# Staging the converted adjacency rows in a DRAM scratch tensor instead of an SBUF buffer, ahead of the DMA transposes

A Trainium2 kernel in raw Bass, reviewed for correctness before it was run.

## The reference

~~~python
import numpy as np
import jax
import jax.numpy as jnp
def _softmax(x, axis=-1):
    return jax.nn.softmax(x, axis=axis)
def _gelu(x):
    return jax.nn.gelu(x, approximate=True)
def _silu(x):
    return jax.nn.silu(x)
def _sigmoid(x):
    return jax.nn.sigmoid(x)
def _layernorm(x, axis=-1, eps=1e-5):
    m = jnp.mean(x, axis=axis, keepdims=True)
    v = jnp.var(x, axis=axis, keepdims=True)
    return (x - m) / jnp.sqrt(v + eps)
def _scatter_add(tgt, idx, src, axis=0):
    return tgt.at[idx].add(src)
def _segment_sum(src, seg, n):
    return jax.ops.segment_sum(src, seg, n)
kernel_name = 'mk_adj_preln_d2_adj_256_64c5e9'
def setup_inputs(seed: int = 0):
    np.random.seed(seed)
    _w = jnp.asarray
    def _rec_inputs():
        import jax
        import jax.numpy as jnp
        _gk = jax.random.key(seed)
        x = -0.0002928 + 1 * jax.random.normal(jax.random.fold_in(_gk, 1), (8, 2048, 256), jnp.float32)
        _w = (1.0 + jnp.arange(2048, dtype=jnp.float32)) ** -0.5
        _w = _w / _w.mean()
        _pij = jnp.clip(0.00195312 * _w[:, None] * _w[None, :], 0.0, 1.0)
        _a = jax.random.uniform(jax.random.fold_in(_gk, 2), (8, 2048, 2048)) < _pij
        adj = _a.astype(jnp.int32)
        return x, adj
    x, adj = _rec_inputs()
    def _L0_gnn_setup():
        import jax, jax.numpy as jnp
        import numpy as np
        NEG_INF = -1000000000.0
        LEAKY_SLOPE = 0.2
        key = jax.random.key(seed)
        k1, k2, k3, k4, k5 = jax.random.split(key, 5)
        B, N, F_in, F_out = (8, 2048, 256, 256)
        x = jax.random.normal(k1, (B, N, F_in), dtype=jnp.float32)
        adj = jax.random.randint(k2, (B, N, N), 0, 2, dtype=jnp.int32)
        W = jax.random.normal(k3, (F_out, F_in), dtype=jnp.float32) * 0.05
        a_src = jax.random.normal(k4, (F_out,), dtype=jnp.float32) * 0.05
        a_dst = jax.random.normal(k5, (F_out,), dtype=jnp.float32) * 0.05
        return {'x': x, 'adj': adj, 'W': W, 'a_src': a_src, 'a_dst': a_dst}
    _L0_gnn_all = _L0_gnn_setup()
    _L0_gnn_in = {k: v for k, v in _L0_gnn_all.items() if k in ('W', 'a_src', 'a_dst', )}
    del _L0_gnn_all
    def _L1_gnn_setup():
        import jax, jax.numpy as jnp
        import numpy as np
        NEG_INF = -9000000000000000.0
        ALPHA = 0.2
        key = jax.random.key(seed)
        k1, k2, k3, k4 = jax.random.split(key, 4)
        B, N, C_IN, C_OUT, H = (8, 2048, 256, 256, 4)
        node_feats = jax.random.normal(k1, (B, N, C_IN), dtype=jnp.float32)
        adj_matrix = jax.random.randint(k2, (B, N, N), 0, 2, dtype=jnp.int32)
        eye = jnp.eye(N, dtype=jnp.int32)[None]
        adj_matrix = jnp.maximum(adj_matrix, eye)
        W = jax.random.normal(k3, (C_OUT, C_IN), dtype=jnp.float32) * (1.414 / np.sqrt(C_IN))
        b = jnp.zeros((C_OUT,), dtype=jnp.float32)
        a = jax.random.normal(k4, (H, 2 * (C_OUT // H)), dtype=jnp.float32) * 0.1
        return {'node_feats': node_feats, 'adj_matrix': adj_matrix, 'W': W, 'b': b, 'a': a}
    _L1_gnn_all = _L1_gnn_setup()
    _L1_gnn_in = {k: v for k, v in _L1_gnn_all.items() if k in ('W', 'b', 'a', )}
    del _L1_gnn_all
    return {
        "x": x,
        "adj": adj,
        "L0_gnn_W": _L0_gnn_in["W"],
        "L0_gnn_a_src": _L0_gnn_in["a_src"],
        "L0_gnn_a_dst": _L0_gnn_in["a_dst"],
        "L1_gnn_W": _L1_gnn_in["W"],
        "L1_gnn_b": _L1_gnn_in["b"],
        "L1_gnn_a": _L1_gnn_in["a"],
    }
def reference(x, adj, L0_gnn_W, L0_gnn_a_src, L0_gnn_a_dst, L1_gnn_W, L1_gnn_b, L1_gnn_a):
    import jax
    import jax.numpy as jnp
    def _L0_gnn_ref(x, adj, W, a_src, a_dst):
        import jax, jax.numpy as jnp
        import numpy as np
        NEG_INF = -1000000000.0
        LEAKY_SLOPE = 0.2
        h = jnp.einsum('bnf,of->bno', x, W)
        s_src = h @ a_src
        s_dst = h @ a_dst
        e = s_src[:, :, None] + s_dst[:, None, :]
        e = jax.nn.leaky_relu(e, negative_slope=LEAKY_SLOPE)
        e = jnp.where(adj == 0, jnp.float32(NEG_INF), e)
        alpha = jax.nn.softmax(e, axis=-1)
        h_prime = jnp.einsum('bij,bjo->bio', alpha, h)
        return h_prime
    def _L1_gnn_ref(node_feats, adj_matrix, W, b, a):
        import jax, jax.numpy as jnp
        import numpy as np
        NEG_INF = -9000000000000000.0
        ALPHA = 0.2
        B, N, _ = node_feats.shape
        H, two_c = a.shape
        c = two_c // 2
        f = (jnp.einsum('bni,oi->bno', node_feats, W) + b).reshape(B, N, H, c)
        a_src, a_dst = (a[:, :c], a[:, c:])
        s_src = jnp.einsum('bnhc,hc->bnh', f, a_src)
        s_dst = jnp.einsum('bnhc,hc->bnh', f, a_dst)
        logits = jax.nn.leaky_relu(s_src[:, :, None, :] + s_dst[:, None, :, :], ALPHA)
        logits = jnp.where(adj_matrix[..., None] == 1, logits, NEG_INF)
        probs = jax.nn.softmax(logits, axis=2)
        out = jnp.einsum('bijh,bjhc->bihc', probs, f)
        return out.reshape(B, N, H * c)
    h = jnp.maximum(_layernorm(x, axis=-1), 0.0)
    x = x + _L0_gnn_ref(h, adj, L0_gnn_W, L0_gnn_a_src, L0_gnn_a_dst)
    h = jnp.maximum(_layernorm(x, axis=-1), 0.0)
    x = x + _L1_gnn_ref(h, adj, L1_gnn_W, L1_gnn_b, L1_gnn_a)
    return x
_drawn_inputs = setup_inputs
def setup_inputs(seed=0):
    import zlib
    import numpy as np
    out = dict(_drawn_inputs(seed))
    spreads = {'L1_gnn_b': (0.0, 0.1)}
    factors = {}
    for name, (base, spread) in spreads.items():
        noise = np.random.default_rng([zlib.crc32(name.encode()), seed]).standard_normal(out[name].shape)
        drawn = base * np.exp(spread * noise) if base else spread * noise
        out[name] = jnp.asarray(drawn.astype(out[name].dtype))
    for name, factor in factors.items():
        out[name] = (out[name] * factor).astype(out[name].dtype)
    return out
~~~

## The kernel before

This version passed the check below.

Parts that the change does not touch are left out, as marked.

~~~python
import concourse.bass as bass
from concourse import mybir
from contextlib import ExitStack
def gat_two_layers(nc: bass.Bass, x_in: bass.AP, adj: bass.AP, W0: bass.AP, a0_src: bass.AP, a0_dst: bass.AP,
                   W1: bass.AP, b1: bass.AP, a1: bass.AP, out: bass.AP):
    fp32, bf16, fp16 = mybir.dt.float32, mybir.dt.bfloat16, mybir.dt.float16
    u8, i8, u32, fp8 = mybir.dt.uint8, mybir.dt.int8, mybir.dt.uint32, mybir.dt.float8e4
    ALU, ACT, AX = mybir.AluOpType, mybir.ActivationFunctionType, mybir.AxisListType
    B, N, F = x_in.shape
    P = 128
    KC = F // P
    NJ = N // P
    CH = 4
    NC = NJ // CH
    CI = CH * P
    H = a1.shape[0]
    C = F // H
    E0 = F + 2
    EH = C + 2
    E1 = H * EH
    HEADS = (1, H)
    COLS = (E0, E1)
    RING = 4
    JG = 4
    G = NJ // JG
    HG = H * G
    BRING = 4
    CRING = 2
    AB_GROUPS = [0, 1]
    B_GROUPS = [0, 1, 4, 7, 10, 13]
    LEAD = 4
    CF = C + 1
    NS, NN = 3 * CF, 2 * CF
    ROWS = CH
    LOW = 2.0 ** 11
    LEAKY = 0.2
    EPS = 1e-5
    TINY = 1.2e-38
    CHUNKS = B * NC
    UNITS = P // NJ
    XSLOTS = 2 * NC
    MSLOTS = NC + 2
    def order(do_a, do_b, do_l):
        events = []
        for h in range(H):
            last = h == H - 1
            a = [("A", G * h + i) for i in range(G)] if do_a else [None] * G
            g = [("G", h, i) for i in range(G)] if do_b else [None] * G
            load = [("L", 2, h)] if do_l else []
            ea = [("EA",)] if do_a and last else []
            x1 = [("X1", 0)] if do_a and do_b and last else []
            eb = [("EB", h)] if do_b else []
            if not last:
                events += [a[0], a[1], g[0], g[1], a[2]] + load + [g[2], a[3], g[3]] + eb
            else:
                events += [a[0], a[1], a[2], a[3]] + ea + [g[0], g[1]] + load
                events += [g[2], g[3]] + x1 + eb
        return [e for e in events if e]
    def compared(kind):
        vec = {"A": [], "AB": AB_GROUPS, "B": B_GROUPS}[kind]
        return vec, [i for i in range(HG) if i not in vec]
    def vector_order(kind, events):
        work = [e for e in events if e[0] in ("A", "G", "X1")]
        own = compared(kind)[0]
        out_order = []
        for i, e in enumerate(work):
            nxt = work[i + 1] if i + 1 < len(work) else None
            if e[0] == "A":
                if nxt and nxt[0] == "G" and G * nxt[1] + nxt[2] not in own:
                    out_order += [("N", nxt[1], nxt[2]), e, ("S", nxt[1], nxt[2])]
                else:
                    out_order += [e]
            elif e[0] == "X1":
                out_order += [e]
            elif ("N", e[1], e[2]) not in out_order:
                out_order += [("C0", e[1], e[2])] if G * e[1] + e[2] in own else []
                out_order += [("N", e[1], e[2]), ("S", e[1], e[2])]
            if e[0] == "G" and e[1:] == (1, 0):
                out_order += [("MEAN",)]
        return out_order
    step_a = order(1, 0, 1)
    STEP_A_FIRST, STEP_A, STEP_A_END = step_a, step_a[:4] + [("X1", 1)] + step_a[4:], [("X1", 0)]
    STEP_AB, STEP_AB_NO_LOAD, STEP_B = order(1, 1, 1), order(1, 1, 0), order(0, 1, 0)
    NR = CRING
    ctx = ExitStack()
    with ctx:
        def sb(name, shape, dt=fp32):
            return ctx.enter_context(nc.sbuf_tensor(name, shape, dt))
        def pb(name, shape, dt=fp32):
            return ctx.enter_context(nc.psum_tensor(name, shape, dt))
        def sem(name):
            return ctx.enter_context(nc.semaphore(name))
        AT_TILES = max(BRING * 2 * JG * CI, NJ * E1 * 4)
        AT_C = AT_TILES + RING * CI * 4
        AT_NUMA = AT_C + CRING * JG * CI
        AT_NUMS = AT_NUMA + CH * (F + 1) * 4
        AT_NUMN = AT_NUMS + CH * NS * 4
        shared = sb("shared", [P, AT_NUMN + CH * NN * 4], u8)
        def part(at, size, dt):
            return shared[:, at:at + size].bitcast(dt)
        bits = part(0, BRING * 2 * JG * CI, fp8).rearrange("p (r t j i) -> p r t j i", r=BRING, t=2, j=JG // 2)
        tiles = part(AT_TILES, RING * CI * 4, fp32).rearrange("p (r i) -> p r i", r=RING)
        cmp = part(AT_C, CRING * JG * CI, i8).rearrange("p (r j i) -> p r j i", r=CRING, j=JG // 2)
        numA = part(AT_NUMA, CH * (F + 1) * 4, fp32).rearrange("p (k e) -> p k e", k=CH)
        numS = part(AT_NUMS, CH * NS * 4, fp32).rearrange("p (k e) -> p k e", k=CH)
        numN = part(AT_NUMN, CH * NN * 4, fp32).rearrange("p (k e) -> p k e", k=CH)
        S1 = part(0, NJ * E1 * 4, fp32).rearrange("p (j e) -> p j e", j=NJ)
        yT = part(AT_TILES, 2 * KC * CI * 4, fp32).rearrange("p (s k i) -> p s k i", s=2, k=KC)
        y = part(AT_C, 2 * CH * F * 4, fp32).rearrange("p (s k f) -> p s k f", s=2, k=CH)
        Wn = part(AT_TILES, 2 * KC * F * 4, fp32).rearrange("p (l k f) -> p l k f", l=2, k=KC)
        split = part(AT_NUMS, CH * H * CF * 4, fp32).rearrange("p (j e) -> p j e", e=CF)
        squares = part(AT_NUMS, KC * F * 4, fp32).rearrange("p (k f) -> p k f", k=KC)
        assert AT_C + 2 * CH * F * 4 <= AT_NUMS
        assert 2 * CI <= E1 * 4
        c0 = sb("c0", [P, JG // 2, 2 * CI], u8)
        mask = sb("mask", [P, MSLOTS, NJ // 2, 2 * CI], u8)
        xb = sb("xb", [P, XSLOTS, CH, F])
        S0 = sb("S0", [P, NJ, E0])
        Sw = sb("Sw", [P, NJ, H, 3, CF], bf16)
        Sv = sb("Sv", [P, NJ, H, 2, CF], fp16)
        Rb = sb("Rb", [P, H + 1, CI])
        adj_rows = sb("adj_rows", [P, ROWS, N], fp8)
        WT = [sb("WT0", [P, KC, E0]), sb("WT1", [P, KC, E1])]
        a_cols = sb("a_cols", [P, KC, 2 + 2 * H])
        b_col = sb("b_col", [P, KC])
        bias = sb("bias", [P, E1])
        ident = sb("ident", [P, P])
        mean_h = [sb("mean_h0", [P, E0]), sb("mean_h1", [P, E1])]
        ysum = sb("ysum", [P, 2, KC, NC])
        ysums = sb("ysums", [P, KC])
        stats = sb("stats", [P, 3, CH, 6])
        mv = sb("mv", [P, 3, CH, 2])
        var_eps = sb("var_eps", [P, 3, CH])
        neg_mean = sb("neg_mean", [P, 3, CH])
        half = sb("half", [P, CH])
        minus_half = sb("minus_half", [P, CH])
        minus_one = sb("minus_one", [P, CH])
        alone_now = sb("alone_now", [P, CH])
        rstd = sb("rstd", [P, 2, NC, CH])
        shift = sb("shift", [P, 2, NC, CH])
        w_norm = sb("w_norm", [P, KC])
        b_abs = sb("b_abs", [P, KC])
        f_bound = sb("f_bound", [P, KC])
        scale = sb("scale", [P, H])
        scale_inv = sb("scale_inv", [P, H])
        d_part = [sb("d_part0", [P, 1]), sb("d_part1", [P, H])]
        d_max = [sb("d_max0", [P, 1]), sb("d_max1", [P, H])]
        dd = [sb("dd0", [P, NJ, 1]), sb("dd1", [P, NJ, H])]
        ss = [sb("ss0", [P, NJ, 1]), sb("ss1", [P, NJ, H])]
        w = [sb("w0", [P, NJ, 1]), sb("w1", [P, NJ, H])]
        v = [sb("v0", [P, NJ, 1]), sb("v1", [P, NJ, H])]
        wv = sb("wv", [P, NJ, H])
        R = sb("R", [P, UNITS, NJ])
        R_rows = sb("R_rows", [UNITS * NJ, P])
        Rs = sb("Rs", [P, NJ, H])
        alone = sb("alone", [P, NC, CH])
        denA = sb("denA", [P, CH])
        denB = sb("denB", [P, CH])
        R_dram = nc.dram_tensor("R_dram", [B, UNITS, N], fp32, kind="Internal").ap()
        accA = pb("accA", [P, CH, 512])
        accB = pb("accB", [P, 3, 512])
        misc_ps = pb("misc_ps", [P, 512])
        S_AT = ((0, 0), (0, NS), (1, 0), (2, 0))
        N_AT = ((1, NS), (1, NS + NN), (2, NS), (2, NS + NN))
        def sums(kind, h):
            return accA if kind == "B" and h % 2 == 0 else accB
        names = """w_loaded consts prep_t prep_e bound setup x_loaded0 x_loaded1 x_loaded2 x_loaded3 adj0 adj1 adj2 adj3
            mask_in0 mask_in1 mask_in2 mask_in3
            stats_done0 stats_done1 mv_ready0 mv_ready1 ve_ready0 ve_ready1 rstd_ready0 rstd_ready1
            norm_ready0 norm_ready1 y_ready yt_turned yt_ready feat_done feat_moved0 feat_moved1
            chain exp_ready scaled hv_ready ones_ready s_made s_chain n_made n_high n_rest sw_ready sv_ready
            misc_done misc_used tile_ready tile_free c_ready c0_ready n_ready bits_ready bits_free
            a_moved a_den a_rec a_sum x1_ready mean_added b_moved b_sum b_den x2_ready
            out_done rows_out rb_in0 rb_in1 rb_in2 rb_in3 rb_in4 passed""".split()
        S = {n: sem(n) for n in names}
        x_loaded = [S[f"x_loaded{t}"] for t in range(NC)]
        adj_loaded = [S[f"adj{r}"] for r in range(ROWS)]
        mask_in = [S[f"mask_in{r}"] for r in range(ROWS)]
        rb_in = [S[f"rb_in{u}"] for u in range(H + 1)]
        def of_pair(w, first, count):
            return slice(2 * first + w, 2 * (first + count), 2)
        def heads_view(L, col):
            if L == 0:
                return S0[:, :, F + col:F + col + 1]
            return S1.rearrange("p j (h e) -> p j h e", h=H)[:, :, :, C + col]
        def layer_index(ph, L):
            return 2 * ph if L == 0 else 2 * ph - 1
        def compares_before(kind, n):
            if kind == "B":
                first = NC * (B - 1)
                return [len(ab) * first + len(b) * (n - (NC + first))
                        for ab, b in zip(compared("AB"), compared("B"))]
            return [len(ab) * (n - NC) for ab in compared("AB")]
        def misc_before_layer(kind, ph, L):
            if kind == "A":
                return 0
            return 6 * ph - 3 + (3 if L == 0 else 0)
        def compared_before(kind, n, h):
            own, theirs = [sum(i < G * h + G for i in part_) for part_ in compared(kind)[::-1]]
            before = compares_before(kind, n)
            return before[1] + own, before[0] + theirs
        def wait(eng, s, value):
            if not isinstance(value, int) or value > 0:
                eng.wait_ge(s, value)
        def wait_alone(eng, s, value):
            wait(eng, s, value)
            eng.sem_inc(S["passed"], 1)
        def phases_written_out(eng, features, steps, first_chunk):
            features("A", 0)
            first_chunk()
            steps("A", STEP_A_FIRST, 0, 0)
            for c in range(1, NC):
                steps("A", STEP_A, 0, c)
            steps("A", STEP_A_END, 0, NC - 1)
            for ph in range(1, B):
                features("AB", ph)
                for c in range(NC):
                    steps("AB", STEP_AB if ph < B - 1 or c < NC - 2 else STEP_AB_NO_LOAD, ph, c)
            features("B", B)
            for c in range(NC):
                steps("B", STEP_B, B, c)
        def phases(eng, features, steps, first_chunk=lambda: None):
            features("A", 0)
            first_chunk()
            steps("A", STEP_A_FIRST, 0, 0)
            with eng.Fori(1, NC) as c:
                steps("A", STEP_A, 0, c)
            steps("A", STEP_A_END, 0, NC - 1)
            with eng.Fori(1, B - 1) as ph:
                features("AB", ph)
                with eng.Fori(0, NC - 1) as c:
                    steps("AB", STEP_AB, ph, c)
                steps("AB", STEP_AB, ph, NC - 1)
            features("AB", B - 1)
            with eng.Fori(0, NC - 2) as c:
                steps("AB", STEP_AB, B - 1, c)
            steps("AB", STEP_AB_NO_LOAD, B - 1, NC - 2)
            steps("AB", STEP_AB_NO_LOAD, B - 1, NC - 1)
            features("B", B)
            with eng.Fori(0, NC) as c:
                steps("B", STEP_B, B, c)
        block = ctx.enter_context(nc.Block())
        @block.sync
        def _(sp):
            def load_x(m, t):
                return sp.dma_start(xb[:, m % XSLOTS, :, :].rearrange("p (t w) f -> p t (w f)", w=2),
                                    x_rows[m, :, :, :]).then_inc(x_loaded[t], 16)
            def turn_mask(q):
                for r in range(CH):
                    sp.wait_ge(adj_loaded[r], 16 * q + 16)
                    sp.dma_start_transpose(mask[:, q % MSLOTS, :, :].bitcast(bf16)[:, :, r * P:(r + 1) * P],
                                           adj_rows[:, r, :].bitcast(bf16)).then_inc(mask_in[r], 16)
            x_rows = x_in.rearrange("b (c t p w) f -> (b c) p t (w f)", t=CH // 2, p=P, w=2)
            out_rows = out.rearrange("b (c t p w) f -> (b c) p t (w f)", t=CH // 2, p=P, w=2)
            for L, Wd in enumerate((W0, W1)):
                sp.dma_start(Wn[:, L, :, :], Wd.rearrange("(k p) f -> p k f", p=P)).then_inc(S["w_loaded"], 16)
            sp.wait_ge(S["consts"], 1)
            with nc.allow_non_contiguous_dma("small vectors, once"):
                for col, a in enumerate((a0_dst, a0_src)):
                    sp.dma_start(a_cols[:, :, col], a.rearrange("(k p) -> p k", p=P)).then_inc(S["w_loaded"], 16)
                sp.dma_start(b_col[:, :], b1.rearrange("(k p) -> p k", p=P)).then_inc(S["w_loaded"], 16)
                for h in range(H):
                    p0, k = h * C % P, h * C // P
                    for which in range(2):
                        sp.dma_start(a_cols[p0:p0 + C, k, 2 + 2 * h + which],
                                     a1[h, (1 - which) * C:(2 - which) * C]).then_inc(S["w_loaded"], 16)
            sp.dma_start(bias[:, :].rearrange("p (h e) -> p h e", h=H)[:, :, 0:C],
                         b1.rearrange("(h c) -> h c", h=H).partition_broadcast(P)).then_inc(S["w_loaded"], 16)
            for m in range(XSLOTS):
                if m >= NC:
                    sp.wait_ge(x_loaded[m - NC], 16)
                load_x(m, m % NC)
            def store(m):
                sp.wait_ge(S["x2_ready"], H * m + (H + 1))
                sp.dma_start(out_rows[m, :, :, :],
                             xb[:, m % XSLOTS, :, :].rearrange("p (t w) f -> p t (w f)", w=2)).then_inc(S["out_done"], 16)
                sp.wait_ge(S["out_done"], 16 * m + 16)
            def store_rows(kind, ph, L):
                i, units = layer_index(ph, L), slice(H, H + 1) if L == 0 else slice(0, H)
                sp.wait_ge(S["misc_used"], misc_before_layer(kind, ph, L) + 3)
                sp.dma_start(R_dram[ph - L, units, :].rearrange("u (j p) -> (u j) p", p=P),
                             R_rows[units.start * NJ:units.stop * NJ, :]).then_inc(S["rows_out"], 16)
                sp.wait_ge(S["rows_out"], 16 * i + 16)
            def load_rb(b, c, u):
                sp.dma_start(Rb[:, u, :], R_dram[b, u, c * CI:(c + 1) * CI].partition_broadcast(P)).then_inc(rb_in[u], 16)
            def step(kind, ph, c):
                n = NC * ph + c
                if kind != "A" and c + 1 < NC:
                    for h in range(H):
                        on_act, on_dve = compared_before(kind, n, h)
                        sp.wait_ge(S["c_ready"], on_act)
                        sp.wait_ge(S["c0_ready"], on_dve)
                        load_rb(ph - 1, c + 1, h)
                        if h == H - 2 and kind != "B":
                            sp.wait_ge(S["tile_ready"], NJ * n + NJ)
                            load_rb(ph, c + 1, H)
                elif c + 1 < NC:
                    sp.wait_ge(S["tile_ready"], NJ * n + NJ)
                    load_rb(ph, c + 1, H)
                m = n - NC
                if kind != "A":
                    store(m)
                    if m + XSLOTS < CHUNKS:
                        load_x(m + XSLOTS, c)
                if m + MSLOTS < CHUNKS:
                    turn_mask(m + MSLOTS)
            turn_mask(0)
            for ph in range(B + 1):
                kind = "A" if ph == 0 else "AB" if ph < B else "B"
                if kind != "A":
                    store_rows(kind, ph, 1)
                    for h in range(H):
                        load_rb(ph - 1, 0, h)
                if kind != "B":
                    store_rows(kind, ph, 0)
                    load_rb(ph, 0, H)
                if kind == "A":
                    turn_mask(1)
                for c in range(NC):
                    step(kind, ph, c)
        @block.gpsimd
        def _(pool):
            adj_view = adj.rearrange("b (q t p w) n -> (b q) t w p n", t=CH // 2, p=P, w=2)
            def load_adj(q, r):
                wait(pool, mask_in[r], 16 * q)
                pool.dma_start(adj_rows[:, r, :], adj_view[q, r // 2, r % 2, :, :]).then_inc(adj_loaded[r], 16)
            pool.sem_inc(S["x1_ready"], 1)
            pool.sem_inc(S["norm_ready1"], 1)
            pool.sem_inc(S["x2_ready"], 1)
            pool.memset(a_cols[:, :, :], 0.0).then_inc(S["consts"], 1)
            for r in range(ROWS):
                load_adj(0, r)
            pool.memset(half[:, :], 0.5)
            pool.memset(minus_half[:, :], -0.5)
            pool.memset(minus_one[:, :], -1.0)
            pool.memset(R[:, :, :], 0.0)
            pool.memset(ident[:, :], 0.0).then_inc(S["consts"], 1)
            pool.wait_ge(S["consts"], 2)
            pool.affine_select(out=ident[:, :], in_=ident[:, :], compare_op=ALU.not_equal, fill=1.0, base=0,
                               pattern=[[-1, P]], channel_multiplier=1).then_inc(S["consts"], 1)
            pool.wait_ge(S["bound"], 1)
            pool.tensor_tensor(w_norm[:, :], w_norm[:, :], half[:, 0:KC], ALU.pow).then_inc(S["bound"], 1)
            pool.wait_ge(S["bound"], 4)
            pool.tensor_tensor(scale[:, :], scale_inv[:, :], minus_one[:, 0:H], ALU.pow).then_inc(S["bound"], 1)
            def norm(L, n, slot, place):
                mv_ready, ve_ready = S[f"mv_ready{L}"], S[f"ve_ready{L}"]
                rstd_ready, norm_ready = S[f"rstd_ready{L}"], S[f"norm_ready{L}"]
                if L == 0:
                    wait_alone(pool, norm_ready, n - 1)
                wait_alone(pool, mv_ready, n + 1)
                pool.tensor_scalar(var_eps[:, slot, :], mv[:, slot, :, 1], EPS, None, ALU.add)
                pool.tensor_scalar(neg_mean[:, slot, :], mv[:, slot, :, 0], -1.0, None, ALU.mult)\
                    .then_inc(ve_ready, 1)
                pool.wait_ge(ve_ready, n + 1)
                pool.tensor_tensor(rstd[:, L, place, :], var_eps[:, slot, :], minus_half[:, :], ALU.pow)\
                    .then_inc(rstd_ready, 1)
                pool.wait_ge(rstd_ready, n + 1)
                pool.tensor_tensor(shift[:, L, place, :], rstd[:, L, place, :], neg_mean[:, slot, :], ALU.mult)\
                    .then_inc(norm_ready, 1)
            def features(kind, ph):
                if kind == "A":
                    for t in range(NC):
                        norm(0, t, t % 2, t)
                    return
                if kind == "AB":
                    for t in range(NC):
                        norm(0, NC * ph + t, t % 2, t)
                wait_alone(pool, S["exp_ready"], 4 * ph)
                pool.tensor_tensor(v[1][:, :, :], v[1][:, :, :],
                                   scale[:, :].unsqueeze(1).to_broadcast([P, NJ, H]), ALU.mult)
                pool.tensor_tensor(Rs[:, :, :], R[:, 0:H, :].rearrange("p u j -> p j u"),
                                   scale_inv[:, :].unsqueeze(1).to_broadcast([P, NJ, H]), ALU.mult)\
                    .then_inc(S["scaled"], 1)
                wait_alone(pool, S["scaled"], ph)
                def raw_of(t):
                    return S1[:, CH * t:CH * t + CH, :].rearrange("p j (h e) -> p (j h) e", h=H)[:, :, 0:CF]
                def rest(t):
                    high = Sv[:, CH * t:CH * t + CH, :, 0, :].rearrange("p j h e -> p (j h) e")
                    wait_alone(pool, S["n_high"], NC * (ph - 1) + (t + 1))
                    pool.tensor_tensor(raw_of(t), raw_of(t), high, ALU.subtract).then_inc(S["n_rest"], 1)
                for t in range(NC):
                    wait_alone(pool, S["s_made"], NC * (ph - 1) + (t + 1))
                    vs = v[1][:, CH * t:CH * t + CH, :].rearrange("p j h -> p (j h)").unsqueeze(2)
                    pool.tensor_tensor(raw_of(t), raw_of(t), vs.to_broadcast([P, CH * H, CF]), ALU.mult)\
                        .then_inc(S["n_made"], 1)
                    if t:
                        rest(t - 1)
                rest(NC - 1)
            def steps(kind, events, ph, c):
                n = ph * NC + c
                for e in events:
                    if e[0] == "X1":
                        norm(1, n - e[1], 2, c - e[1])
                    elif e[0] == "EB":
                        h = e[1]
                        g = H * (n - NC) + h
                        xs = xb[:, (n + NC) % XSLOTS, :, h * C:(h + 1) * C]
                        ns, nn = numS[:, :, 0:CF], numN[:, :, 0:CF]
                        def done(i):
                            wait_alone(pool, S["b_sum"], 6 * g + (i + 1))
                        wait_alone(pool, S["b_moved"], g + 2)
                        if h == 0:
                            wait_alone(pool, S["mean_added"], n - (NC - 1))
                        low = numN[:, :, CF:2 * CF]
                        pool.tensor_scalar(low, low, 1 / LOW, None, ALU.mult)
                        pool.tensor_tensor(ns, ns, numS[:, :, CF:2 * CF], ALU.add).then_inc(S["b_sum"], 1)
                        done(0)
                        pool.tensor_tensor(nn, nn, low, ALU.add)
                        pool.tensor_tensor(ns, ns, numS[:, :, 2 * CF:3 * CF], ALU.add).then_inc(S["b_sum"], 1)
                        done(1)
                        r_rows = Rs[:, :, :].rearrange("p (c k) h -> p c k h", k=CH)[:, c, :, h:h + 1]
                        pool.tensor_tensor(nn, nn, r_rows.to_broadcast([P, CH, CF]), ALU.mult)\
                            .then_inc(S["b_sum"], 1)
                        done(2)
                        pool.tensor_tensor(ns, ns, nn, ALU.add).then_inc(S["b_sum"], 1)
                        done(3)
                        pool.tensor_scalar(denB[:, :], ns[:, :, C], TINY, None, ALU.max).then_inc(S["b_sum"], 1)
                        done(4)
                        pool.tensor_tensor(denB[:, :], denB[:, :], minus_one[:, :], ALU.pow)\
                            .then_inc(S["b_sum"], 1)
                        done(5)
                        pool.tensor_tensor(ns[:, :, 0:C], ns[:, :, 0:C],
                                           denB[:, :].unsqueeze(2).to_broadcast([P, CH, C]), ALU.mult)\
                            .then_inc(S["b_den"], 1)
                        wait_alone(pool, S["b_den"], g + 1)
                        pool.tensor_tensor(xs, xs, ns[:, :, 0:C], ALU.add).then_inc(S["x2_ready"], 1)
                    elif e[0] == "L":
                        load_adj(n + e[1], e[2])
            def first_chunk():
                for r in range(ROWS):
                    load_adj(1, r)
            phases_written_out(pool, features, steps, first_chunk)
        @block.scalar
        def _(act):
            act.sem_inc(S["a_moved"], 1)
            act.sem_inc(S["b_moved"], 1)
            for L in range(2):
                for k in range(KC):
                    i = 2 * (KC * L + k)
                    act.wait_ge(S["prep_t"], i + 1)
                    src = accA[:, 0, 0:F]
                    if L == 0:
                        nc.scalar.activation(WT[0][:, k, 0:F], src, ACT.Copy).then_inc(S["prep_e"], 1)
                    else:
                        nc.scalar.activation(WT[1][:, k, :].rearrange("p (h e) -> p h e", h=H)[:, :, 0:C],
                                             src.rearrange("p (h c) -> p h c", h=H), ACT.Copy)\
                            .then_inc(S["prep_e"], 1)
                    act.wait_ge(S["prep_t"], i + 2)
                    if L == 0:
                        nc.scalar.activation(WT[0][:, k, F:F + 2], accA[:, 1, 0:2], ACT.Copy)\
                            .then_inc(S["prep_e"], 1)
                    else:
                        nc.scalar.activation(WT[1][:, k, :].rearrange("p (h e) -> p h e", h=H)[:, :, C:C + 2],
                                             accA[:, 1, 0:2 * H].rearrange("p (h e) -> p h e", h=H), ACT.Copy)\
                            .then_inc(S["prep_e"], 1)
            act.wait_ge(S["prep_t"], 4 * KC + 1)
            nc.scalar.activation(bias[:, :].rearrange("p (h e) -> p h e", h=H)[:, :, C:C + 2],
                                 accA[:, 2, 0:2 * H].rearrange("p (h e) -> p h e", h=H), ACT.Copy)\
                .then_inc(S["prep_e"], 1)
            def move_rows(kind, ph, L):
                i = layer_index(ph, L)
                act.wait_ge(S["misc_done"], misc_before_layer(kind, ph, L) + 3)
                wait(act, S["rows_out"], 16 * i)
                nc.scalar.activation(R_rows[:, :], misc_ps[:, 0:P], ACT.Copy).then_inc(S["misc_used"], 1)
            def norm(ph, L, t, ks=range(CH)):
                f, s = NC * layer_index(ph, L) + t, t % 2
                wait(act, S["yt_turned"], f - 1)
                wait_alone(act, S[f"norm_ready{L}"], NC * (ph - L) + (t + 1 + L))
                for k in ks:
                    nc.scalar.activation(y[:, s, k, :], xb[:, (NC * (ph - L) + t) % XSLOTS, k, :], ACT.Relu,
                                         bias=shift[:, L, t, k:k + 1], scale=rstd[:, L, t, k:k + 1])\
                        .then_inc(S["y_ready"], 1)
            def features(kind, ph):
                def move_yt(L, t):
                    f, s = NC * layer_index(ph, L) + t, t % 2
                    act.wait_ge(S["yt_turned"], f + 1)
                    wait(act, S["feat_done"], CH * (f - 1))
                    for k in range(KC):
                        nc.scalar.activation(yT[:, s, k, :], accA[:, k, :], ACT.Copy,
                                             accum_out=ysum[:, L, k, t:t + 1]).then_inc(S["yt_ready"], 1)
                def move_features(t, ks):
                    for k in ks:
                        act.wait_ge(S["feat_done"], CH * (NC * layer_index(ph, 0) + t) + (k + 1))
                        nc.scalar.activation(S0[:, CH * t + k, :], accA[:, 2 + k % 2, 0:E0], ACT.Copy)\
                            .then_inc(S["feat_moved0"], 1)
                def exps(L):
                    i = layer_index(ph, L)
                    act.wait_ge(S["chain"], 4 * i + 4)
                    nc.scalar.activation(v[L][:, :, :], dd[L][:, :, :], ACT.Exp, scale=LEAKY)\
                        .then_inc(S["exp_ready"], 1)
                    if L == 1:
                        nc.scalar.activation(wv[:, :, :], dd[1][:, :, :], ACT.Exp)
                    nc.scalar.activation(w[L][:, :, :], dd[L][:, :, :], ACT.Exp, scale=1 - LEAKY)
                    units = slice(H, H + 1) if L == 0 else slice(0, H)
                    nc.scalar.activation(R[:, units, :].rearrange("p u j -> p j u"), ss[L][:, :, :], ACT.Exp,
                                         scale=-(1 - LEAKY)).then_inc(S["exp_ready"], 1)
                    act.wait_ge(S["exp_ready"], 2 * i + 2)
                def scale_features(t):
                    for j in range(CH * t, CH * t + CH):
                        nc.scalar.activation(S0[:, j, 0:F], S0[:, j, 0:F], ACT.Copy, scale=v[0][:, j, :])
                    js = slice(CH * t, CH * t + CH)
                    nc.scalar.activation(S0[:, js, F:F + 1], v[0][:, js, :], ACT.Copy).then_inc(S["hv_ready"], 1)
                def low(t):
                    act.wait_ge(S["n_rest"], NC * (ph - 1) + (t + 1))
                    nc.scalar.activation(Sv[:, CH * t:CH * t + CH, :, 1, :].rearrange("p j h e -> p (j h) e"),
                                         S1[:, CH * t:CH * t + CH, :]
                                         .rearrange("p j (h e) -> p (j h) e", h=H)[:, :, 0:CF],
                                         ACT.Copy, scale=LOW).then_inc(S["sv_ready"], 1)
                if kind != "A":
                    move_yt(1, 0)
                    wait(act, S["x1_ready"], NC * ph + 1)
                    norm(ph, 1, 1)
                    for t in range(1, NC):
                        move_yt(1, t)
                        if t + 1 < NC:
# ... lines 516 to 603 left out
        def _(pe):
            pe.wait_ge(S["consts"], 3)
            pe.wait_ge(S["w_loaded"], 16 * (6 + 2 * H))
            for L in range(2):
                acols = a_cols[:, :, 0:2] if L == 0 else a_cols[:, :, 2:2 + 2 * H]
                na = 2 * HEADS[L]
                for k in range(KC):
                    i = 2 * (KC * L + k)
                    wait(pe, S["prep_e"], i)
                    for o in range(KC):
                        last = nc.tensor.transpose(accA[:, 0, o * P:(o + 1) * P],
# ... lines 615 to 630 left out
            def features(kind, ph):
                def turn_y(L, t):
                    f, s = NC * layer_index(ph, L) + t, t % 2
                    wait(pe, S["yt_ready"], 2 * f)
                    for k in range(CH):
                        pe.wait_ge(S["y_ready"], CH * f + (k + 1))
# ... lines 637 to 652 left out
                def turn_max(L):
                    i, m = layer_index(ph, L), misc_before_layer(kind, ph, L)
                    pe.wait_ge(S["chain"], 4 * i + 1)
                    wait(pe, S["misc_used"], m)
                    for h in range(HEADS[L]):
                        last = nc.tensor.transpose(misc_ps[:, h * P:(h + 1) * P],
# ... lines 659 to 743 left out
        def _(dve):
# ... lines 745 to 882 left out
            def steps(kind, events, ph, c):
# ... lines 884 to 886 left out
                for e in vector_order(kind, events):
                    if e[0] == "A":
                        j = e[1]
                        if j == 0:
                            dve.wait_ge(rb_in[H], 16 * n + 16)
                            for r in range(ROWS):
                                dve.wait_ge(mask_in[r], 16 * n + 16)
                        if j % 2 == 0:
                            dve.wait_ge(S["tile_free"], NJ * n + (j + 2))
# ... lines 896 to 964 left out
def kernel(x, adj, L0_gnn_W, L0_gnn_a_src, L0_gnn_a_dst, L1_gnn_W, L1_gnn_b, L1_gnn_a):
# ... lines 966 to 972 left out
    args = [nc.dram_tensor(name, a.shape, mybir.dt.from_np(a.dtype), kind="ExternalInput").ap()
            for name, a in arrays.items()]
    out = nc.dram_tensor("out", arrays["in_x"].shape, mybir.dt.float32, kind="ExternalOutput").ap()
# ... lines 976 to 978 left out
~~~

## The change

The adjacency matrix is converted to one-byte values by a casting DMA on the GpSimd queue and then transposed by SP into the `mask` slots. The change moves the intermediate from the four-row SBUF buffer `adj_rows` to a DRAM tensor `adj_bytes` that has its own place for every chunk and row group. This frees 8 KiB per partition of SBUF. Because no place is ever reused, GpSimd no longer waits for an earlier transpose before it issues the next load, so loads can run further ahead.

~~~diff
--- before.py
+++ after.py
@@ -118,9 +118,8 @@
         S0 = sb("S0", [P, NJ, E0])
         Sw = sb("Sw", [P, NJ, H, 3, CF], bf16)
         Sv = sb("Sv", [P, NJ, H, 2, CF], fp16)
         Rb = sb("Rb", [P, H + 1, CI])
-        adj_rows = sb("adj_rows", [P, ROWS, N], fp8)
         WT = [sb("WT0", [P, KC, E0]), sb("WT1", [P, KC, E1])]
         a_cols = sb("a_cols", [P, KC, 2 + 2 * H])
         b_col = sb("b_col", [P, KC])
         bias = sb("bias", [P, E1])
@@ -155,8 +154,9 @@
         Rs = sb("Rs", [P, NJ, H])
         alone = sb("alone", [P, NC, CH])
         denA = sb("denA", [P, CH])
         denB = sb("denB", [P, CH])
+        adj_bytes = nc.dram_tensor("adj_bytes", [CHUNKS, CH, P, N], fp8, kind="Internal").ap()
         R_dram = nc.dram_tensor("R_dram", [B, UNITS, N], fp32, kind="Internal").ap()
         accA = pb("accA", [P, CH, 512])
         accB = pb("accB", [P, 3, 512])
         misc_ps = pb("misc_ps", [P, 512])
@@ -248,9 +248,9 @@
             def turn_mask(q):
                 for r in range(CH):
                     sp.wait_ge(adj_loaded[r], 16 * q + 16)
                     sp.dma_start_transpose(mask[:, q % MSLOTS, :, :].bitcast(bf16)[:, :, r * P:(r + 1) * P],
-                                           adj_rows[:, r, :].bitcast(bf16)).then_inc(mask_in[r], 16)
+                                           adj_bytes[q, r, :, :].bitcast(bf16)).then_inc(mask_in[r], 16)
             x_rows = x_in.rearrange("b (c t p w) f -> (b c) p t (w f)", t=CH // 2, p=P, w=2)
             out_rows = out.rearrange("b (c t p w) f -> (b c) p t (w f)", t=CH // 2, p=P, w=2)
             for L, Wd in enumerate((W0, W1)):
                 sp.dma_start(Wn[:, L, :, :], Wd.rearrange("(k p) f -> p k f", p=P)).then_inc(S["w_loaded"], 16)
@@ -321,10 +321,9 @@
         @block.gpsimd
         def _(pool):
             adj_view = adj.rearrange("b (q t p w) n -> (b q) t w p n", t=CH // 2, p=P, w=2)
             def load_adj(q, r):
-                wait(pool, mask_in[r], 16 * q)
-                pool.dma_start(adj_rows[:, r, :], adj_view[q, r // 2, r % 2, :, :]).then_inc(adj_loaded[r], 16)
+                pool.dma_start(adj_bytes[q, r, :, :], adj_view[q, r // 2, r % 2, :, :]).then_inc(adj_loaded[r], 16)
             pool.sem_inc(S["x1_ready"], 1)
             pool.sem_inc(S["norm_ready1"], 1)
             pool.sem_inc(S["x2_ready"], 1)
             pool.memset(a_cols[:, :, :], 0.0).then_inc(S["consts"], 1)
~~~

## The check

The check is the build for the chip, then a run in the instruction-level simulator with its race detector on. The run must end, and the outputs must be finite and agree with the reference within bounds. The ways it can end:

A. it passes
B. a data race: two accesses to the same memory (SBUF, PSUM or DRAM) that nothing orders, a PSUM bank conflict among them
C. a semaphore race: a wait that different increments can meet, or an increment or clear that is not ordered with a wait and can change what the wait sees
D. deadlock or hang: instructions wait on each other for ever, whether the build finds the cycle, the simulator stops, or the run times out
E. NaN or inf turns up in an output or on the way
F. wrong values: finite, but they differ from the reference by more than the check allows
G. a read of memory that was never written or still holds another tile's data, or an access out of bounds
H. the build refuses the kernel: no space, an operand or instruction that the hardware rules do not allow, or a check of the builder such as low-precision accumulation
I. the chip stops the program with an error

## The review, before the run

**Sizes.** N = 2048, P = 128, so NJ = 16, CH = 4, NC = 4, CHUNKS = 32, MSLOTS = 6. `adj_bytes` is 32 × 4 × 128 × 2048 bytes, or 32 MiB of DRAM.

**Bytes of `adj_bytes`.** Each `[q, r]` block is written once by `load_adj(q, r)` and read once by `turn_mask(q)`. There is no reuse, so dropping the wait opens no write-after-read hazard on data. The read-after-write order rests only on `sp.wait_ge(adj_loaded[r], 16 * q + 16)`.

**`adj_loaded[r]`, least trusted.** The removed line `wait(pool, mask_in[r], 16 * q)` did two jobs. It protected the SBUF row. It also kept at most one load per `r` in flight: load q was issued only after transpose q-1 finished, and that transpose had itself waited for load q-1.

What GpSimd does now:
- It issues `load_adj(0, r)` for all r during set-up.
- `features("A", 0)` runs four `norm(0, …)` calls. These wait on `mv_ready0`, `ve_ready0`, `rstd_ready0` and `norm_ready0`, which concern x only.
- `first_chunk()` issues `load_adj(1, r)`.
- `STEP_A_FIRST` holds only "A", "L" and "EA" events. GpSimd acts only on "L", so `load_adj(2, r)` follows with no wait at all.

Loads 1 and 2 of the same r are therefore issued almost back to back on one semaphore, and load 0 may also still be open. SP waits for 16, then 32, then 48. The value 16 can be reached as 12 increments from load 0 and 4 from load 1. The value 32 can be reached with load 1 incomplete and load 2 partly done.

The Trainium skill's page "DMA: Bandwidth & Descriptors" says the 16 increments come from engines that finish independently. It gives this very case of two in-flight DMAs sharing a semaphore, and asks for one semaphore per in-flight slot. Being on the same GpSimd queue does not order their completions.

The kernel respects this elsewhere. The x prologue has `if m >= NC: sp.wait_ge(x_loaded[m - NC], 16)` before it reuses a semaphore. `store` and `store_rows` wait for each completion.

**`mask_in[r]`.** This loses the same protection. Formerly load q waited for transpose q-1, so transpose q could not overlap it. Now `turn_mask(0)` and `turn_mask(1)` are separated only by `store_rows` and `load_rb`, and neither looks at `mask_in`. `turn_mask(2)` comes after `tile_ready >= 16`, which proves transpose 0 finished but not transpose 1. The DVE wait `dve.wait_ge(mask_in[r], 16 * n + 16)` can then be met by increments of two transposes.

**Mask slots.** `turn_mask(m + MSLOTS)` follows `store(m)` in the AB phases. `x2_ready` then shows that the last head of chunk m is finished, so reuse of the slot stays safe.

**Deadlock.** The change only removes a wait. Every load and transpose is still issued, with 32 × 16 increments per semaphore. No cycle is added.

**Build.** The cast stays on GpSimd, which is the queue that may cast. The transpose stays on SP, works on a 2-byte view and writes SBUF from `[128, 1024]`. The innermost DRAM dimension is contiguous, so the `bitcast` is sound. A DRAM source might be handled differently from an SBUF one, which leaves a small risk. SBUF use falls.

**Numerics and uninitialised reads.** Values and layout are unchanged. If each load completes before the next one starts, the result is right. If they do not, a transpose could read unwritten DRAM, but the ambiguous semaphore wait comes before that as the fault.

**Other accesses.** PSUM, `Rb`, `xb` and the shared region are untouched by the change.

A detector that assumes in-order completion within a queue would let this through. The care the kernel takes with `x_loaded` speaks against that.

Chances: A 9%, B 8%, C 75%, D 1%, E 1%, F 1%, G 2%, H 3%, I 0%.

Forecast: C.

## The result

The version failed with a semaphore race.

~~~text
SemaphoreRace: Pool (I-940) increments semaphore 110:adj0 from 16 to 32 and is not ordered after SP (I-80)'s wait for it >= 16, which can be met by Pool (I-885) (incremented it to 16) and also by this update: on hardware the wait may pass after either.
~~~

## The repair

A later version passed the same check. Against the failing version:

~~~diff
--- before.py
+++ after.py
@@ -316,18 +316,19 @@
                     load_rb(ph, 0, H)
                 if kind == "A":
                     turn_mask(1)
                 for c in range(NC):
                     step(kind, ph, c)
         @block.gpsimd
         def _(pool):
             adj_view = adj.rearrange("b (q t p w) n -> (b q) t w p n", t=CH // 2, p=P, w=2)
             def load_adj(q, r):
+                wait(pool, mask_in[r], 16 * q)
                 pool.dma_start(adj_bytes[q, r, :, :], adj_view[q, r // 2, r % 2, :, :]).then_inc(adj_loaded[r], 16)
             pool.sem_inc(S["x1_ready"], 1)
             pool.sem_inc(S["norm_ready1"], 1)
             pool.sem_inc(S["x2_ready"], 1)
             pool.memset(a_cols[:, :, :], 0.0).then_inc(S["consts"], 1)
             for r in range(ROWS):
                 load_adj(0, r)
             pool.memset(half[:, :], 0.5)
             pool.memset(minus_half[:, :], -0.5)
~~~

## Why

**The fault.** The change deleted `wait(pool, mask_in[r], 16 * q)` from `load_adj`, because each `adj_bytes[q, r, :, :]` has its own place and no row needs protecting from reuse. The semaphore is still reused: every `load_adj(q, r)` ends in `.then_inc(adj_loaded[r], 16)`, with one semaphore per `r` for all 32 chunks.

**The tool's message by count.** For `adj0`, r is 0.
- SP's wait for >= 16 is `sp.wait_ge(adj_loaded[r], 16 * q + 16)` with q = 0, inside `turn_mask(0)`.
- The update that brings the semaphore to 16 (I-885) is `load_adj(0, 0)` from the Pool set-up loop.
- The update from 16 to 32 (I-940) is the second load on that semaphore, `load_adj(1, 0)` from `first_chunk`.

Between those two loads Pool waits on `consts`, on `bound`, and on the semaphores of the four `norm(0, t, t % 2, t)` calls. None of these is a completion of load 0 or of a transpose. SP issues the x loads that feed the norms before it reaches `turn_mask(0)`, so finishing the norms does not prove that SP has passed its wait. The DVE lines behind `mv_ready0` are left out; the message confirms that the path does not exist.

The 16 increments of one load come separately from 16 engines. With two loads open, SP's 16 can be made of some increments from each. SP then transposes chunk 0 while part of it has not landed.

**The repair.** It restores one line, `wait(pool, mask_in[r], 16 * q)`. For q = 1 Pool waits for `mask_in[0]` to reach 16, which means that transpose 0 is complete. SP issued that transpose only after its own wait on `adj_loaded[0]` had passed. So the increment from 16 to 32 is now ordered after that wait, and after all 16 increments of load 0.

The same holds for every later q: load q follows transpose q-1, which followed load q-1. At most one load per `r` is open, so this cures the fault and does not merely silence the check. It also puts transpose q after transpose q-1 on `mask_in[r]`.

**What has nothing to do with it.** The repair keeps `adj_bytes` in DRAM, the removal of `adj_rows`, and the transpose from `adj_bytes[q, r, :, :].bitcast(bf16)`. That version passed, so moving the buffer was sound. The price is the extra run-ahead of the loads.

**Not settled.** The report names only the pair of loads 0 and 1 on `adj0`. Whether the later loads, the other three semaphores or `mask_in` would have been reported next is not shown. Having Pool wait on `adj_loaded[r]` for `16 * q`, in the manner of the x prologue, would order the loads but would not by itself order the transposes on `mask_in` (not run). Separate semaphores for the loads that may be open together would keep some run-ahead (not run).

## On a chip

It can do harm on a chip. The Trainium skill's page "DMA: Bandwidth & Descriptors" says that with two DMAs in flight on one semaphore a wait can pass before the earlier one has fully landed, and reports stale partitions observed on trn2. Here, by the code, the transpose would then take bytes of `adj_bytes` not yet written into `mask`; how often that would happen in this kernel is not shown.

## The review in hindsight

The forecast was right. The deciding step was to ask what else the deleted wait had ordered: "It also kept at most one load per `r` in flight". From there the review listed the waits of the `norm` calls that stand between the loads, saw that they concern x and no adjacency load or transpose, and built the mixed count of 12 and 4.

There is one small flaw of emphasis. The review put loads 1 and 2 in front because they are "issued almost back to back", and said of load 0 that it "may also still be open", though its first mixed count, 12 and 4, is of loads 0 and 1. The reported pair is loads 0 and 1. The norms between them take time, but they order nothing against SP's wait, and order is what the check looks at. Following SP's program from the x loads to `turn_mask(0)` would have pointed to this pair as the first.

## What to carry to other kernels

When a buffer gets a private place for each trip and its reuse wait is dropped, look at the semaphore separately: it may still be shared by all trips, and the dropped wait may have been all that kept one DMA in flight on it. For each increment, name the instruction that orders it after the previous wait on the same semaphore, or after the previous increment is complete. Waits on unrelated work in between do not count, however long they take. Where the waits on a semaphore count its DMAs one by one, either issue each DMA after the one before it is complete, for which issue order on one queue is no substitute, or give each in-flight DMA its own.
